# A change to a kernel

A Trainium2 kernel in Tile for eight cores. Each change is traced through the code before it is run; then its result is given, and at the end why.

## The inputs

From the reference program:

~~~python
kernel_name = 'mk_vit_tower_cls_d1_tok_img256_3e24b0'
~~~

The reference program's inputs, by name, type and shape, before any split over the cores:

~~~text
x: bfloat16 [32, 256, 64, 64]
cls_tok: bfloat16 [1, 1, 256]
L0_tok_ln_q_w: bfloat16 [256]
L0_tok_ln_q_b: bfloat16 [256]
L0_tok_Wq: bfloat16 [256, 256]
L0_tok_ln_kv_w: bfloat16 [256]
L0_tok_ln_kv_b: bfloat16 [256]
L0_tok_Wkv: bfloat16 [512, 256]
L0_tok_proj_w: bfloat16 [256, 256]
L0_tok_proj_b: bfloat16 [256]
L0_attn_W_ih: bfloat16 [256, 256]
L0_attn_W_hh: bfloat16 [256, 256]
L0_attn_b_ih: bfloat16 [256]
L0_attn_b_hh: bfloat16 [256]
L0_ffn_router_w: bfloat16 [8, 256]
L0_ffn_w1: bfloat16 [8, 256, 256]
L0_ffn_b1: bfloat16 [8, 256]
L0_ffn_w2: bfloat16 [8, 256, 256]
L0_ffn_b2: bfloat16 [8, 256]
~~~

## The kernel

This version passes the check below.

~~~python
import numpy as np
import concourse.bass as bass
import concourse.tile as tile
from concourse import mybir
AF = mybir.ActivationFunctionType
OP = mybir.AluOpType
AX = mybir.AxisListType
F32 = mybir.dt.float32
BF = mybir.dt.bfloat16
NG = 8
BIG = 1.0e30
def input_shard_spec():
    return {"x": (None, None, ("core_a", "core_b", "hbm"), None)}
def _consts():
    ident = np.eye(128, dtype=np.float32)
    pool = np.zeros((128, 8), np.float32)
    tok = np.arange(128)
    pool[tok, 2 * (tok // 32) + (tok % 8) // 4] = 1.0 / 16
    row = np.arange(128)
    p2 = (row // 8) % 2
    mask_l = np.zeros((128, 128), np.float32)
    mask_l[0, :] = np.where(p2 == 0, -BIG, 0)
    mask_l[1, :] = np.where(p2 == 1, -BIG, 0)
    px2 = (tok % 8) // 4
    mask_r = np.zeros((128, 128), np.float32)
    mask_r[0, :] = px2 != 0
    mask_r[1, :] = px2 != 1
    hm = np.zeros((128, 4), np.float32)
    hm[row, row // 32] = 1.0
    ones2 = np.zeros((128, 128), np.float32)
    ones2[0:2, :] = 1.0
    return np.concatenate([ident, pool, mask_l, mask_r, hm, ones2], axis=1).astype(np.float32)
def kernel(tc, ins, outs):
    nc = tc.nc
    out = outs[0]
    V, S, G, PE = nc.vector, nc.scalar, nc.gpsimd, nc.tensor
    x = ins["x"]
    carr = _consts()
    NCST = carr.shape[1]
    cdram = nc.inline_tensor(carr)
    from contextlib import ExitStack
    with ExitStack() as es:
        const = es.enter_context(tc.sbuf_pool(name="const", bufs=1))
        wrk = es.enter_context(tc.sbuf_pool(name="wrk", bufs=2))
        sml = es.enter_context(tc.sbuf_pool(name="sml", bufs=3))
        ps = es.enter_context(tc.psum_pool(name="ps", bufs=1))
        def mm_ps(shape, dt=F32, tag="mm", bufs=3):
            return ps.tile(shape, dt, name="p_" + tag, tag=tag, bufs=bufs)
        cst = const.tile([128, NCST], BF, name="cst")
        G.dma_start(cst[:], cdram[:, :])
        o = 0
        ident = cst[:, 0:128]
        poolm = cst[:, 128:136]
        mask_l = cst[:, 136:264]
        mask_r = cst[:, 264:392]
        hmask = cst[:, 392:396]
        ones2 = cst[:, 396:524]
        xg = []
        for g in range(NG):
            t = wrk.tile([128, 2, 4, 512], BF, name="x", bufs=3)
            xg.append(t)
        def load_x(g):
            for ch in range(2):
                src = x[4 * g:4 * g + 4, ch * 128:(ch + 1) * 128, :, :].rearrange("i c r w -> c i (r w)")
                nc.sync.dma_start(xg[g][:, ch, :, :], src)
        load_x(0)
        def bload(name, n=128, eng=None):
            t = const.tile([n, 256], BF, name="b_" + name)
            (eng or S).dma_start(t[:], ins[name].partition_broadcast(n) if False else ins[name][:].unsqueeze(0).broadcast_to([n, 256]))
            return t
        wq_n = const.tile([128, 2, 256], BF, name="wq_n")
        S.dma_start(wq_n[:], ins["L0_tok_Wq"][:, :].rearrange("(a p) c -> p a c", p=128))
        wkv_n = const.tile([128, 4, 256], BF, name="wkv_n")
        S.dma_start(wkv_n[:], ins["L0_tok_Wkv"][:, :].rearrange("(a p) c -> p a c", p=128))
        lqw = bload("L0_tok_ln_q_w")
        lqb = bload("L0_tok_ln_q_b")
        lkw = bload("L0_tok_ln_kv_w")
        lkb = bload("L0_tok_ln_kv_b")
        pjb = bload("L0_tok_proj_b")
        pj_n = const.tile([128, 2, 256], BF, name="pj_n")
        S.dma_start(pj_n[:], ins["L0_tok_proj_w"][:, :].rearrange("(a p) c -> p a c", p=128))
        wih_n = const.tile([128, 2, 256], BF, name="wih_n")
        S.dma_start(wih_n[:], ins["L0_attn_W_ih"][:, :].rearrange("(a p) c -> p a c", p=128))
        whh_n = const.tile([128, 2, 256], BF, name="whh_n")
        S.dma_start(whh_n[:], ins["L0_attn_W_hh"][:, :].rearrange("(a p) c -> p a c", p=128))
        brow = const.tile([128, 256], BF, name="brow")
        V.memset(brow[:], 0.0)
        S.dma_start(brow[0:1, :], ins["L0_attn_b_ih"][:].unsqueeze(0))
        S.dma_start(brow[1:2, :], ins["L0_attn_b_hh"][:].unsqueeze(0))
        rw_n = const.tile([8, 256], BF, name="rw_n")
        S.dma_start(rw_n[:], ins["L0_ffn_router_w"][:, :])
        clsb = const.tile([32, 256], BF, name="clsb")
        S.dma_start(clsb[:], ins["cls_tok"][:, :, :].rearrange("a b c -> (a b) c").broadcast_to([32, 256]))
        for g in range(1, NG):
            load_x(g)
        b2p = const.tile([128, 256], BF, name="b2p")
        V.memset(b2p[:], 0.0)
        S.dma_start(b2p[0:8, :], ins["L0_ffn_b2"][:, :])
        b1_n = const.tile([8, 256], BF, name="b1_n")
        S.dma_start(b1_n[:], ins["L0_ffn_b1"][:, :])
        w1 = const.tile([128, 8, 2, 256], BF, name="w1")
        w2 = const.tile([128, 8, 2, 256], BF, name="w2")
        nc.sync.dma_start(w1[:].rearrange("p e a f -> p (e a) f"), ins["L0_ffn_w1"][:, :, :].rearrange("e (a p) f -> p (e a) f", p=128))
        nc.sync.dma_start(w2[:].rearrange("p e a f -> p (e a) f"), ins["L0_ffn_w2"][:, :, :].rearrange("e (a p) f -> p (e a) f", p=128))
        neghalf = const.tile([128, 16], F32, name="neghalf")
        V.memset(neghalf[:], -0.5)
        onescol = const.tile([128, 1], BF, name="onescol")
        V.memset(onescol[:], 1.0 / 256)
        def fold(dst, src, w_b, scale):
            t = wrk.tile([128, 256], F32, name="fold_t")
            V.tensor_tensor(t[:], src, w_b[:], OP.mult)
            s = sml.tile([128, 1], F32, name="fold_s")
            V.tensor_reduce(s[:], t[:], AX.X, OP.add)
            V.tensor_scalar(s[:], s[:], -1.0 / 256, None, OP.mult)
            V.tensor_scalar(dst, t[:], s[:], scale, OP.add, OP.mult)
        def bias_col(dst, src, b_b, scale):
            t = wrk.tile([128, 256], F32, name="fold_t")
            V.tensor_tensor(t[:], src, b_b[:], OP.mult)
            V.tensor_reduce(dst, t[:], AX.X, OP.add)
            if scale != 1.0:
                V.tensor_scalar(dst, dst, scale, None, OP.mult)
        def wtrans(name, src):
            dst = const.tile([128, 2, 256], BF, name=name)
            p = mm_ps([128, 2, 256], BF)
            for a in range(2):
                for ch in range(2):
                    PE.transpose(p[:, ch, a * 128:(a + 1) * 128], src[:, a, ch * 128:(ch + 1) * 128], ident)
            V.tensor_copy(dst[:], p[:])
            return dst
        wq_f = const.tile([128, 2, 256], BF, name="wq_f")
        wk_f = const.tile([128, 2, 256], BF, name="wk_f")
        wv_f = const.tile([128, 2, 256], BF, name="wv_f")
        qb = const.tile([128, 2], F32, name="qb")
        vb = const.tile([128, 2], F32, name="vb")
        for a in range(2):
            fold(wq_f[:, a, :], wq_n[:, a, :], lqw, 1.0 / 16)
            fold(wk_f[:, a, :], wkv_n[:, a, :], lkw, 1.0)
            fold(wv_f[:, a, :], wkv_n[:, 2 + a, :], lkw, 1.0)
            bias_col(qb[:, a:a + 1], wq_n[:, a, :], lqb, 1.0 / 16)
            bias_col(vb[:, a:a + 1], wkv_n[:, 2 + a, :], lkb, 1.0)
        wqT = wtrans("wqT", wq_f)
        wvT = wtrans("wvT", wv_f)
        pjT = wtrans("pjT", pj_n)
        wihT = wtrans("wihT", wih_n)
        whhT = wtrans("whhT", whh_n)
        rwT = const.tile([128, 2, 8], BF, name="rwT")
        b1T = const.tile([128, 2, 8], F32, name="b1T")
        p = mm_ps([128, 4, 8], BF)
        for ch in range(2):
            PE.transpose(p[:, ch, :], rw_n[:, ch * 128:(ch + 1) * 128], ident[0:8, 0:8])
            PE.transpose(p[:, 2 + ch, :], b1_n[:, ch * 128:(ch + 1) * 128], ident[0:8, 0:8])
        V.tensor_copy(rwT[:], p[:, 0:2, :])
        V.tensor_copy(b1T[:], p[:, 2:4, :])
        atx = []
        for i in range(2):
            t = const.tile([128, 16, 64], BF, name=f"atx{i}")
            G.memset(t[:], 0.0)
            atx.append(t)
        cwp = []
        for i in range(2):
            t = const.tile([128, 128], BF, name=f"cwp{i}")
            G.memset(t[:], 0.0)
            cwp.append(t)
        def ln_stats(src, n):
            st = sml.tile([128, 6], F32, name="bnst")
            V.bn_stats(st[:n, :], src)
            mv = sml.tile([128, 2], F32, name="bnmv")
            V.bn_aggr(mv[:n, :], st[:n, :])
            ve = sml.tile([128, 1], F32, name="bnve")
            V.tensor_scalar(ve[:n, :], mv[:n, 1:2], 1e-5, None, OP.add)
            rs = sml.tile([128, 1], F32, name="bnrs")
            G.tensor_tensor(rs[:n, :], ve[:n, :], neghalf[:n, 0:1], OP.pow)
            return mv, rs
        def ln_apply(dst, src, n):
            mv, rs = ln_stats(src, n)
            V.tensor_scalar(dst, src, mv[:n, 0:1], rs[:n, :], OP.subtract, OP.mult)
        def transpose_rows(dst, src, n):
            p = mm_ps([128, 2, 128], BF)
            for ch in range(2):
                PE.transpose(p[:, ch, 0:n], src[:n, ch * 128:(ch + 1) * 128], ident[0:n, 0:n])
            S.copy(dst, p[:, :, 0:n])
        def rnn_pre(xnT, n):
            rp = ps.tile([128, 2, 128], F32, name="p_rnn", tag="rnn", bufs=1)
            first = True
            for oh in range(2):
                PE.matmul(rp[:, oh, 0:n], brow[:, oh * 128:(oh + 1) * 128], ones2[:, 0:n], start=first, stop=False, skip_group_check=True)
                first = False
                for ch in range(2):
                    PE.matmul(rp[:, oh, 0:n], wihT[:, ch, oh * 128:(oh + 1) * 128], xnT[:, ch, 0:n], start=False, stop=False, skip_group_check=True)
            return rp
        def rnn_steps(rp, hT, h_prev, nsteps, w):
            for t in range(nsteps):
                sl = slice(t * w, (t + 1) * w)
                if h_prev is not None:
                    for oh in range(2):
                        for kh in range(2):
                            PE.matmul(rp[:, oh, sl], whhT[:, kh, oh * 128:(oh + 1) * 128], h_prev[:, kh, :], start=False, stop=True, skip_group_check=True)
                S.activation(hT[:, :, sl], rp[:, :, sl], AF.Tanh)
                h_prev = hT[:, :, sl]
            return h_prev
        last_exp = [None]
        def post_rnn(h0, hT, n, ynT_dst, cwt, acc0):
            hp = mm_ps([128, 256], BF)
            for kh in range(2):
                PE.transpose(hp[:n, kh * 128:(kh + 1) * 128], hT[:, kh, 0:n], ident)
            h1 = wrk.tile([128, 256], F32, name="h1")
            V.tensor_tensor(h1[:n, :], hp[:n, :], h0, OP.add)
            yn = wrk.tile([128, 256], BF, name="yn")
            ln_apply(yn[:n, :], h1[:n, :], n)
            G.tensor_tensor(acc0[:n, :], h1[:n, :], yn[:n, :], OP.add)
            transpose_rows(ynT_dst, yn, n)
            lp = mm_ps([128, 8])
            for ch in range(2):
                PE.matmul(lp[:n, :], ynT_dst[:, ch, :], rwT[:, ch, :], start=ch == 0, stop=ch == 1)
            lg = sml.tile([128, 8], F32, name="lg")
            V.tensor_copy(lg[:n, :], lp[:n, :])
            m8 = sml.tile([128, 8], F32, name="m8")
            V.max(m8[:n, :], lg[:n, :])
            d = sml.tile([128, 8], F32, name="lgd")
            V.tensor_scalar(d[:n, :], lg[:n, :], m8[:n, 0:1], None, OP.subtract)
            e = sml.tile([128, 8], F32, name="lge")
            z = sml.tile([128, 1], F32, name="lgz")
            last_exp[0] = S.activation(e[:n, :], d[:n, :], AF.Exp, accum_out=z[:n, :])
            em = sml.tile([128, 8], F32, name="lgem")
            V.scalar_tensor_tensor(em[:n, :], lg[:n, :], m8[:n, 1:2], e[:n, :], OP.is_ge, OP.mult)
            s2 = sml.tile([128, 1], F32, name="lgs2")
            V.tensor_reduce(s2[:n, :], em[:n, :], AX.X, OP.add)
            V.scalar_tensor_tensor(s2[:n, :], z[:n, :], 1e-12, s2[:n, :], OP.mult, OP.max)
            V.reciprocal(s2[:n, :], s2[:n, :])
            V.tensor_scalar(cwt[:n, :], em[:n, :], s2[:n, :], None, OP.mult)
        cls_xn = const.tile([32, 256], BF, name="cls_xn")
        ln_apply(cls_xn[:], clsb[:], 32)
        cls_xnT = const.tile([128, 2, 32], BF, name="cls_xnT")
        transpose_rows(cls_xnT[:], cls_xn, 32)
        rpc = rnn_pre(cls_xnT[:], 32)
        cls_hT = const.tile([128, 2, 32], BF, name="cls_hT")
        rnn_steps(rpc, cls_hT, None, 32, 1)
        ynT = [const.tile([128, 2, 256], BF, name=f"ynT{c}") for c in range(4)]
        cwts = [const.tile([128, 8], F32, name=f"cw{g}") for g in range(NG + 1)]
        accs = [const.tile([128, 256], F32, name=f"acc{g}") for g in range(NG + 1)]
        ynT_cls = const.tile([128, 2, 32], BF, name="ynT_cls")
        post_rnn(clsb[:], cls_hT, 32, ynT_cls[:], cwts[NG], accs[NG])
        h_prev = None
        for g in range(NG):
            X = xg[g]
            def xtile(buf, t, ch):
                return buf[:, ch * 16 + t, :]
            xr = wrk.tile([128, 32, 128], BF, name="xr")
            xin = X[:].rearrange("c a i (p r) -> c (a i p) r", p=2).rearrange("c n (s w) -> c n s w", s=4)
            xou = xr[:].rearrange("c (n b) (k s e) -> c n (b k) s e", b=2, k=4, s=4)
            for n in range(16):
                V.tensor_copy(xou[:, n], xin[:, n].rearrange("c s (q e) -> c q s e", e=8))
            x2 = wrk.tile([128, 32, 128], BF, name="x2")
            for ch in range(2):
                sl = slice(ch * 16, ch * 16 + 16)
                G.tensor_tensor(x2[:, sl, :], xr[:, sl, :], xr[:, sl, :], OP.mult)
            X = xr
            xt = wrk.tile([128, 16, 256], BF, name="xt")
            stp = mm_ps([128, 16, 2])
            rfp = mm_ps([128, 2, 128])
            for q4 in range(4):
                xp = mm_ps([128, 4, 256], BF, tag="xt", bufs=2)
                for tt in range(4):
                    t = q4 * 4 + tt
                    for ch in range(2):
                        PE.transpose(xp[:, tt, ch * 128:(ch + 1) * 128], xtile(X, t, ch), ident)
                V.tensor_copy(xt[:, q4 * 4:(q4 + 1) * 4, :], xp[:])
            for t in range(16):
                for ch in range(2):
                    PE.matmul(rfp[:, ch, t * 8:(t + 1) * 8], xt[:, t, ch * 128:(ch + 1) * 128], poolm, start=(t == 0 and ch == 0), stop=True, skip_group_check=True)
            for t in range(16):
                for ch in range(2):
                    PE.matmul(stp[:, t, 0:1], xtile(X, t, ch), onescol[:], start=(t == 0 and ch == 0), stop=ch == 1, skip_group_check=True)
                for ch in range(2):
                    PE.matmul(stp[:, t, 1:2], xtile(x2, t, ch), onescol[:], start=False, stop=ch == 1, skip_group_check=True)
            sts = sml.tile([128, 16, 2], F32, name="sts")
            V.tensor_copy(sts[:], stp[:])
            msq = sml.tile([128, 16], F32, name="msq")
            V.tensor_tensor(msq[:], sts[:, :, 0], sts[:, :, 0], OP.mult)
            V.scalar_tensor_tensor(msq[:], sts[:, :, 1], 1e-5, msq[:], OP.add, OP.subtract)
            rstd = sml.tile([128, 16], F32, name="rstd")
            G.tensor_tensor(rstd[:], msq[:], neghalf[:], OP.pow)
            rf = wrk.tile([128, 2, 128], BF, name="rf")
            S.copy(rf[:], rfp[:])
            rtp = mm_ps([128, 256], BF)
            for ch in range(2):
                PE.transpose(rtp[:, ch * 128:(ch + 1) * 128], rf[:, ch, :], ident)
            rfb = wrk.tile([128, 256], F32, name="rfb")
            V.tensor_tensor(rfb[:], rtp[:], pjb[:], OP.add)
            _, rq = ln_stats(rtp[:], 128)
            qp = mm_ps([128, 256])
            for ch in range(2):
                PE.matmul(qp[:], rf[:, ch, :], wqT[:, ch, :], start=ch == 0, stop=ch == 1)
            qs = wrk.tile([128, 256], BF, name="qs")
            S.activation(qs[:], qp[:], AF.Copy, scale=rq[:])
            qtp = mm_ps([128, 2, 128], BF)
            for a in range(2):
                PE.transpose(qtp[:, a, :], qs[:, a * 128:(a + 1) * 128], ident)
            T = wrk.tile([128, 2, 128, 8], BF, name="T")
            for a in range(2):
                qblk = wrk.tile([128, 128, 4], BF, name="qblk")
                V.scalar_tensor_tensor(qblk[:], qtp[:, a, :].unsqueeze(2).broadcast_to([128, 128, 4]), qb[:, a:a + 1],
                                       hmask.unsqueeze(1).broadcast_to([128, 128, 4]), OP.add, OP.mult)
                for ch in range(2):
                    tp = mm_ps([128, 128, 4])
                    PE.matmul(tp[:], wk_f[:, a, ch * 128:(ch + 1) * 128], qblk[:], start=True, stop=True)
                    S.copy(T[:, ch, :, a * 4:(a + 1) * 4], tp[:])
            sp = ps.tile([128, 16, 64], F32, name="p_st", tag="st", bufs=1)
            for t in range(16):
                for ch in range(2):
                    PE.matmul(sp[:, t, :], xtile(X, t, ch), T[:, ch, t * 8:(t + 1) * 8, :].rearrange("c p h -> c (p h)"), start=(t % 8 == 0 and ch == 0), stop=ch == 1, skip_group_check=True)
            sc = wrk.tile([128, 16, 16], BF, name="sc")
            for k in range(4):
                r = slice(32 * k, 32 * k + 32)
                V.tensor_tensor(sc[r, :, :], sp[r, :, 16 * k:16 * k + 16], rstd[r, :].unsqueeze(2).broadcast_to([32, 16, 16]), OP.mult)
            sq = mm_ps([128, 2, 128])
            for pk in range(2):
                PE.matmul(sq[:, pk, :], sc[:, pk * 8:(pk + 1) * 8, :].rearrange("p t f -> p (t f)"), ident, start=pk == 0, stop=False, skip_group_check=True)
                PE.matmul(sq[:, pk, :], mask_l, mask_r, start=False, stop=True, skip_group_check=True)
            sqv = sq[:].rearrange("p k (q f) -> p (k q) f", f=32)
            mx = sml.tile([128, 8], F32, name="mx")
            V.tensor_reduce(mx[:], sqv, AX.X, OP.max)
            dd = wrk.tile([128, 8, 32], F32, name="dd")
            V.tensor_tensor(dd[:], sqv, mx[:].unsqueeze(2).broadcast_to([128, 8, 32]), OP.subtract)
            ee = wrk.tile([128, 8, 32], BF, name="ee")
            S.activation(ee[:], dd[:], AF.Exp)
            sm = sml.tile([128, 8], F32, name="sm")
            V.tensor_reduce(sm[:], ee[:], AX.X, OP.add)
            V.reciprocal(sm[:], sm[:])
            aa = wrk.tile([128, 8, 32], BF, name="aa")
            V.tensor_tensor(aa[:], ee[:], sm[:].unsqueeze(2).broadcast_to([128, 8, 32]), OP.mult)
            atp = mm_ps([128, 16, 16], BF)
            for pk in range(2):
                PE.transpose(atp[:, pk * 8:(pk + 1) * 8, :].rearrange("p t f -> p (t f)"), aa[:, pk * 4:(pk + 1) * 4, :].rearrange("p q f -> p (q f)"), ident)
            AT = atx[g % 2]
            for k in range(4):
                r = slice(32 * k, 32 * k + 32)
                V.tensor_tensor(AT[r, :, 16 * k:16 * k + 16], atp[r, :, :], rstd[r, :].unsqueeze(2).broadcast_to([32, 16, 16]), OP.mult)
            z = wrk.tile([128, 2, 8, 128], BF, name="z")
            for ch in range(2):
                for hf in range(2):
                    zp = mm_ps([128, 8, 64])
                    for t8 in range(8):
                        t = hf * 8 + t8
                        PE.matmul(zp[:, t8, :], xt[:, t, ch * 128:(ch + 1) * 128], AT[:, t, :], start=t8 == 0, stop=True, skip_group_check=True)
                    S.copy(z[:, ch, :, hf * 64:(hf + 1) * 64].rearrange("c h p -> c p h"), zp[:].rearrange("c t (p h) -> c (t p) h", h=8))
            op = mm_ps([128, 256])
            for ch in range(2):
                for h in range(8):
                    PE.matmul(op[:, h * 32:(h + 1) * 32], z[:, ch, h, :], wvT[:, ch, h * 32:(h + 1) * 32], start=(ch == 0 and h == 0), stop=ch == 1, skip_group_check=True)
            os_ = wrk.tile([128, 256], BF, name="os")
            S.copy(os_[:], op[:])
            otp = mm_ps([128, 2, 128], BF)
            for a in range(2):
                PE.transpose(otp[:, a, :], os_[:, a * 128:(a + 1) * 128], ident)
            oT = wrk.tile([128, 2, 128], BF, name="oT")
            for a in range(2):
                S.activation(oT[:, a, :], otp[:, a, :], AF.Identity, bias=vb[:, a:a + 1])
            pp = mm_ps([128, 256])
            for a in range(2):
                PE.matmul(pp[:], oT[:, a, :], pjT[:, a, :], start=a == 0, stop=a == 1)
            h0 = wrk.tile([128, 256], F32, name="h0")
            V.tensor_tensor(h0[:], pp[:], rfb[:], OP.add)
            xn = wrk.tile([128, 256], BF, name="xn")
            ln_apply(xn[:], h0[:], 128)
            xnT = wrk.tile([128, 2, 128], BF, name="xnT")
            transpose_rows(xnT[:], xn, 128)
            rp = rnn_pre(xnT[:], 128)
            hT = wrk.tile([128, 2, 128], BF, name="hT")
            h_prev = rnn_steps(rp, hT, h_prev, 4, 32)
            post_rnn(h0[:], hT, 128, ynT[g // 2][:, :, (g % 2) * 128:(g % 2) * 128 + 128], cwts[g], accs[g])
        def ffn(yT, n, tiles):
            hs = wrk.tile([128, 8, 2, 256], BF, name="hs")
            for e in range(8):
                for fh in range(2):
                    hp = mm_ps([128, 256])
                    for ch in range(2):
                        PE.matmul(hp[:, 0:n], w1[:, e, ch, fh * 128:(fh + 1) * 128], yT[:, ch, 0:n], start=ch == 0, stop=ch == 1)
                    ai = S.activation(hs[:, e, fh, 0:n], hp[:, 0:n], AF.Gelu, bias=b1T[:, fh, e:e + 1])
                    tc.add_manual_dep(ai.ins, last_exp[0].ins.name, mybir.DependencyInfo(mybir.DependencyClass.NoSync, mybir.DependencyReason.DATA), reason="act table")
            for (g, o0, m) in tiles:
                cp = cwp[g % 2]
                V.tensor_copy(cp[:m, 0:8], cwts[g][:m, :])
                ctp = mm_ps([128, 128], BF)
                PE.transpose(ctp[:, 0:m], cp[:m, :], ident[:m, :m])
                cT = wrk.tile([128, 128], BF, name="cT")
                S.copy(cT[:, 0:m], ctp[:, 0:m])
                bp = mm_ps([128, 256])
                PE.matmul(bp[:m, :], cT[:, 0:m], b2p[:], start=True, stop=True)
                acc = accs[g]
                V.tensor_tensor(acc[:m, :], bp[:m, :], acc[:m, :], OP.add)
                res = wrk.tile([128, 256], BF, name="res")
                for e in range(8):
                    yp = mm_ps([128, 256], tag="xt", bufs=2)
                    for fh in range(2):
                        PE.matmul(yp[:m, :], hs[:, e, fh, o0:o0 + m], w2[:, e, fh, :], start=fh == 0, stop=fh == 1)
                    dst = res if e == 7 else acc
                    V.scalar_tensor_tensor(dst[:m, :], yp[:m, :], cwts[g][:m, e:e + 1], acc[:m, :], OP.mult, OP.add)
                if g == NG:
                    nc.sync.dma_start(out[:, 0, :], res[:m, :])
                else:
                    every = wrk.tile([128, 8, 256], BF, name="every")
                    with tc.collective(replica_groups=[list(range(8))], shared_outs=[every[:]], sems=1) as cc:
                        (recv,) = cc.sems
                        inc = cc.remote_dma_broadcast_einops(every[:], res[:], remote_sem=recv, repeat="R p f -> S p R f")
                        cc.wait_inc(recv, inc, acquire=[every[:]])
                    for t in range(4):
                        nc.sync.dma_start(out[4 * g + t, 1:257, :].rearrange("(r q) c -> q r c", q=32), every[32 * t:32 * t + 32, :, :])
        ffn(ynT_cls, 32, [(NG, 0, 32)])
        for c in range(4):
            ffn(ynT[c], 256, [(2 * c, 0, 128), (2 * c + 1, 128, 128)])
~~~

## The check

Each version is built for the chip and then run in the instruction-level simulator with its race detector on. The run must end, and the outputs must be finite and agree with the reference within bounds. A version can fail by a data race, a semaphore race, a deadlock, NaN or inf, wrong values, a read of memory that it has not written, or a refusal by the build. The simulator fills memory that was never written with NaN and refuses most reads of bytes that still belong to an earlier tile. Tile gives a tile its slot at its first write; tiles of one tag take their slots in the order in which the code first writes them, while other ready work may be reordered; a deadlock over slots is found when the kernel is built. The race detector takes semaphore waits and drains, with what follows from them, as order. Queue order serves between TensorE's matmuls and transposes, except in the row-tile case below; on another engine it does not order a compute instruction's write after an earlier compute instruction's read, whatever the distance. It also counts as data races, when nothing orders them, two engines on one PSUM bank and 32-partition quadrant, reads included; two matmuls from different row tiles of one tiling mode into one bank and quadrant; and two Pool instructions in which different Q7 cores both read or both write the same 16 partitions, the cores being counted from each operand's start partition. A wait on an engine's compute instruction covers its earlier compute instructions. Most reads of SBUF or PSUM bytes last written under another tensor's name are refused, padding included.

## Change 1, to the kernel above

~~~diff
--- before.py
+++ after.py
@@ -44,7 +44,7 @@
         wrk = es.enter_context(tc.sbuf_pool(name="wrk", bufs=2))
         sml = es.enter_context(tc.sbuf_pool(name="sml", bufs=3))
         ps = es.enter_context(tc.psum_pool(name="ps", bufs=1))
-        def mm_ps(shape, dt=F32, tag="mm", bufs=3):
+        def mm_ps(shape, dt=F32, tag="c", bufs=2):
             return ps.tile(shape, dt, name="p_" + tag, tag=tag, bufs=bufs)
         cst = const.tile([128, NCST], BF, name="cst")
         G.dma_start(cst[:], cdram[:, :])
@@ -127,6 +127,8 @@
                     PE.transpose(p[:, ch, a * 128:(a + 1) * 128], src[:, a, ch * 128:(ch + 1) * 128], ident)
             V.tensor_copy(dst[:], p[:])
             return dst
+        hmf = const.tile([128, 4], F32, name="hmf")
+        V.tensor_copy(hmf[:], hmask)
         wq_f = const.tile([128, 2, 256], BF, name="wq_f")
         wk_f = const.tile([128, 2, 256], BF, name="wk_f")
         wv_f = const.tile([128, 2, 256], BF, name="wv_f")
@@ -140,6 +142,10 @@
             bias_col(vb[:, a:a + 1], wkv_n[:, 2 + a, :], lkb, 1.0)
         wqT = wtrans("wqT", wq_f)
         wvT = wtrans("wvT", wv_f)
+        wk_e = const.tile([128, 2, 4, 256], BF, name="wk_e")
+        for a in range(2):
+            for j in range(4):
+                V.tensor_scalar(wk_e[:, a, j, :], wk_f[:, a, :], hmf[:, j:j + 1], None, OP.mult)
         pjT = wtrans("pjT", pj_n)
         wihT = wtrans("wihT", wih_n)
         whhT = wtrans("whhT", whh_n)
@@ -240,37 +246,44 @@
         accs = [const.tile([128, 256], F32, name=f"acc{g}") for g in range(NG + 1)]
         ynT_cls = const.tile([128, 2, 32], BF, name="ynT_cls")
         post_rnn(clsb[:], cls_hT, 32, ynT_cls[:], cwts[NG], accs[NG])
-        h_prev = None
-        for g in range(NG):
+        state = {"h_prev": None}
+        def xtile(buf, t, ch):
+            return buf[:, ch * 16 + t, :]
+        def stage_a(g, ctx):
             X = xg[g]
-            def xtile(buf, t, ch):
-                return buf[:, ch * 16 + t, :]
-            xr = wrk.tile([128, 32, 128], BF, name="xr")
+            xr = wrk.tile([128, 32, 128], BF, name="xr", bufs=3)
             xin = X[:].rearrange("c a i (p r) -> c (a i p) r", p=2).rearrange("c n (s w) -> c n s w", s=4)
             xou = xr[:].rearrange("c (n b) (k s e) -> c n (b k) s e", b=2, k=4, s=4)
             for n in range(16):
                 V.tensor_copy(xou[:, n], xin[:, n].rearrange("c s (q e) -> c q s e", e=8))
+                if n % 4 == 3:
+                    yield
             x2 = wrk.tile([128, 32, 128], BF, name="x2")
             for ch in range(2):
                 sl = slice(ch * 16, ch * 16 + 16)
                 G.tensor_tensor(x2[:, sl, :], xr[:, sl, :], xr[:, sl, :], OP.mult)
-            X = xr
-            xt = wrk.tile([128, 16, 256], BF, name="xt")
-            stp = mm_ps([128, 16, 2])
-            rfp = mm_ps([128, 2, 128])
+            yield
+            xt = wrk.tile([128, 16, 256], BF, name="xt", bufs=3)
+            rfp = mm_ps([128, 2, 128], tag="ab")
             for q4 in range(4):
                 xp = mm_ps([128, 4, 256], BF, tag="xt", bufs=2)
                 for tt in range(4):
                     t = q4 * 4 + tt
                     for ch in range(2):
-                        PE.transpose(xp[:, tt, ch * 128:(ch + 1) * 128], xtile(X, t, ch), ident)
+                        PE.transpose(xp[:, tt, ch * 128:(ch + 1) * 128], xtile(xr, t, ch), ident)
                 V.tensor_copy(xt[:, q4 * 4:(q4 + 1) * 4, :], xp[:])
+                yield
             for t in range(16):
                 for ch in range(2):
                     PE.matmul(rfp[:, ch, t * 8:(t + 1) * 8], xt[:, t, ch * 128:(ch + 1) * 128], poolm, start=(t == 0 and ch == 0), stop=True, skip_group_check=True)
+            yield
+            rf = wrk.tile([128, 2, 128], BF, name="rf")
+            S.copy(rf[:], rfp[:])
+            yield
+            stp = mm_ps([128, 16, 2], tag="ab")
             for t in range(16):
                 for ch in range(2):
-                    PE.matmul(stp[:, t, 0:1], xtile(X, t, ch), onescol[:], start=(t == 0 and ch == 0), stop=ch == 1, skip_group_check=True)
+                    PE.matmul(stp[:, t, 0:1], xtile(xr, t, ch), onescol[:], start=(t == 0 and ch == 0), stop=ch == 1, skip_group_check=True)
                 for ch in range(2):
                     PE.matmul(stp[:, t, 1:2], xtile(x2, t, ch), onescol[:], start=False, stop=ch == 1, skip_group_check=True)
             sts = sml.tile([128, 16, 2], F32, name="sts")
@@ -278,41 +291,54 @@
             msq = sml.tile([128, 16], F32, name="msq")
             V.tensor_tensor(msq[:], sts[:, :, 0], sts[:, :, 0], OP.mult)
             V.scalar_tensor_tensor(msq[:], sts[:, :, 1], 1e-5, msq[:], OP.add, OP.subtract)
-            rstd = sml.tile([128, 16], F32, name="rstd")
+            rstd = sml.tile([128, 16], F32, name="rstd", bufs=4)
             G.tensor_tensor(rstd[:], msq[:], neghalf[:], OP.pow)
-            rf = wrk.tile([128, 2, 128], BF, name="rf")
-            S.copy(rf[:], rfp[:])
-            rtp = mm_ps([128, 256], BF)
+            ctx.update(xr=xr, xt=xt, rf=rf, rstd=rstd)
+            yield
+        def stage_b(g, ctx):
+            xr, rf, rstd = ctx["xr"], ctx["rf"], ctx["rstd"]
+            rtp = mm_ps([128, 256], BF, tag="ab")
             for ch in range(2):
                 PE.transpose(rtp[:, ch * 128:(ch + 1) * 128], rf[:, ch, :], ident)
-            rfb = wrk.tile([128, 256], F32, name="rfb")
+            rfb = wrk.tile([128, 256], F32, name="rfb", bufs=4)
             V.tensor_tensor(rfb[:], rtp[:], pjb[:], OP.add)
             _, rq = ln_stats(rtp[:], 128)
-            qp = mm_ps([128, 256])
+            yield
+            qp = mm_ps([128, 256], tag="ab")
             for ch in range(2):
                 PE.matmul(qp[:], rf[:, ch, :], wqT[:, ch, :], start=ch == 0, stop=ch == 1)
             qs = wrk.tile([128, 256], BF, name="qs")
             S.activation(qs[:], qp[:], AF.Copy, scale=rq[:])
-            qtp = mm_ps([128, 2, 128], BF)
+            yield
+            qtp = mm_ps([128, 2, 128], BF, tag="ab")
             for a in range(2):
                 PE.transpose(qtp[:, a, :], qs[:, a * 128:(a + 1) * 128], ident)
+            qT = wrk.tile([128, 2, 128], BF, name="qT")
+            for a in range(2):
+                V.tensor_scalar(qT[:, a, :], qtp[:, a, :], qb[:, a:a + 1], None, OP.add)
+            yield
             T = wrk.tile([128, 2, 128, 8], BF, name="T")
             for a in range(2):
-                qblk = wrk.tile([128, 128, 4], BF, name="qblk")
-                V.scalar_tensor_tensor(qblk[:], qtp[:, a, :].unsqueeze(2).broadcast_to([128, 128, 4]), qb[:, a:a + 1],
-                                       hmask.unsqueeze(1).broadcast_to([128, 128, 4]), OP.add, OP.mult)
-                for ch in range(2):
-                    tp = mm_ps([128, 128, 4])
-                    PE.matmul(tp[:], wk_f[:, a, ch * 128:(ch + 1) * 128], qblk[:], start=True, stop=True)
-                    S.copy(T[:, ch, :, a * 4:(a + 1) * 4], tp[:])
-            sp = ps.tile([128, 16, 64], F32, name="p_st", tag="st", bufs=1)
-            for t in range(16):
-                for ch in range(2):
-                    PE.matmul(sp[:, t, :], xtile(X, t, ch), T[:, ch, t * 8:(t + 1) * 8, :].rearrange("c p h -> c (p h)"), start=(t % 8 == 0 and ch == 0), stop=ch == 1, skip_group_check=True)
+                for ch in range(2):
+                    tp = mm_ps([128, 4, 128], tag="ab")
+                    for j in range(4):
+                        PE.matmul(tp[:, j, :], wk_e[:, a, j, ch * 128:(ch + 1) * 128], qT[:, a, :], start=j == 0, stop=True, skip_group_check=True)
+                    S.copy(T[:, ch, :, a * 4:(a + 1) * 4].rearrange("c p h -> c h p"), tp[:])
+                    yield
             sc = wrk.tile([128, 16, 16], BF, name="sc")
-            for k in range(4):
-                r = slice(32 * k, 32 * k + 32)
-                V.tensor_tensor(sc[r, :, :], sp[r, :, 16 * k:16 * k + 16], rstd[r, :].unsqueeze(2).broadcast_to([32, 16, 16]), OP.mult)
+            for hf in range(2):
+                sp = mm_ps([128, 8, 64], tag="st", bufs=1)
+                for t8 in range(8):
+                    t = hf * 8 + t8
+                    for ch in range(2):
+                        PE.matmul(sp[:, t8, :], xtile(xr, t, ch), T[:, ch, t * 8:(t + 1) * 8, :].rearrange("c p h -> c (p h)"), start=(t8 == 0 and ch == 0), stop=ch == 1, skip_group_check=True)
+                for k in range(4):
+                    r = slice(32 * k, 32 * k + 32)
+                    V.tensor_tensor(sc[r, hf * 8:hf * 8 + 8, :], sp[r, :, 16 * k:16 * k + 16], rstd[r, hf * 8:hf * 8 + 8].unsqueeze(2).broadcast_to([32, 8, 16]), OP.mult)
+                yield
+            ctx.update(sc=sc, rfb=rfb)
+        def stage_c(g, ctx):
+            xt, sc, rstd, rfb = ctx["xt"], ctx["sc"], ctx["rstd"], ctx["rfb"]
             sq = mm_ps([128, 2, 128])
             for pk in range(2):
                 PE.matmul(sq[:, pk, :], sc[:, pk * 8:(pk + 1) * 8, :].rearrange("p t f -> p (t f)"), ident, start=pk == 0, stop=False, skip_group_check=True)
@@ -322,13 +348,16 @@
             V.tensor_reduce(mx[:], sqv, AX.X, OP.max)
             dd = wrk.tile([128, 8, 32], F32, name="dd")
             V.tensor_tensor(dd[:], sqv, mx[:].unsqueeze(2).broadcast_to([128, 8, 32]), OP.subtract)
+            yield
             ee = wrk.tile([128, 8, 32], BF, name="ee")
-            S.activation(ee[:], dd[:], AF.Exp)
+            last_exp[0] = S.activation(ee[:], dd[:], AF.Exp)
+            yield
             sm = sml.tile([128, 8], F32, name="sm")
             V.tensor_reduce(sm[:], ee[:], AX.X, OP.add)
             V.reciprocal(sm[:], sm[:])
             aa = wrk.tile([128, 8, 32], BF, name="aa")
             V.tensor_tensor(aa[:], ee[:], sm[:].unsqueeze(2).broadcast_to([128, 8, 32]), OP.mult)
+            yield
             atp = mm_ps([128, 16, 16], BF)
             for pk in range(2):
                 PE.transpose(atp[:, pk * 8:(pk + 1) * 8, :].rearrange("p t f -> p (t f)"), aa[:, pk * 4:(pk + 1) * 4, :].rearrange("p q f -> p (q f)"), ident)
@@ -336,6 +365,7 @@
             for k in range(4):
                 r = slice(32 * k, 32 * k + 32)
                 V.tensor_tensor(AT[r, :, 16 * k:16 * k + 16], atp[r, :, :], rstd[r, :].unsqueeze(2).broadcast_to([32, 16, 16]), OP.mult)
+            yield
             z = wrk.tile([128, 2, 8, 128], BF, name="z")
             for ch in range(2):
                 for hf in range(2):
@@ -344,36 +374,70 @@
                         t = hf * 8 + t8
                         PE.matmul(zp[:, t8, :], xt[:, t, ch * 128:(ch + 1) * 128], AT[:, t, :], start=t8 == 0, stop=True, skip_group_check=True)
                     S.copy(z[:, ch, :, hf * 64:(hf + 1) * 64].rearrange("c h p -> c p h"), zp[:].rearrange("c t (p h) -> c (t p) h", h=8))
+                    yield
             op = mm_ps([128, 256])
             for ch in range(2):
                 for h in range(8):
                     PE.matmul(op[:, h * 32:(h + 1) * 32], z[:, ch, h, :], wvT[:, ch, h * 32:(h + 1) * 32], start=(ch == 0 and h == 0), stop=ch == 1, skip_group_check=True)
             os_ = wrk.tile([128, 256], BF, name="os")
             S.copy(os_[:], op[:])
+            yield
             otp = mm_ps([128, 2, 128], BF)
             for a in range(2):
                 PE.transpose(otp[:, a, :], os_[:, a * 128:(a + 1) * 128], ident)
             oT = wrk.tile([128, 2, 128], BF, name="oT")
             for a in range(2):
                 S.activation(oT[:, a, :], otp[:, a, :], AF.Identity, bias=vb[:, a:a + 1])
+            yield
             pp = mm_ps([128, 256])
             for a in range(2):
                 PE.matmul(pp[:], oT[:, a, :], pjT[:, a, :], start=a == 0, stop=a == 1)
             h0 = wrk.tile([128, 256], F32, name="h0")
             V.tensor_tensor(h0[:], pp[:], rfb[:], OP.add)
+            ctx.update(h0=h0)
+            yield
+        def stage_d(g, ctx):
+            h0 = ctx["h0"]
             xn = wrk.tile([128, 256], BF, name="xn")
             ln_apply(xn[:], h0[:], 128)
+            yield
             xnT = wrk.tile([128, 2, 128], BF, name="xnT")
             transpose_rows(xnT[:], xn, 128)
             rp = rnn_pre(xnT[:], 128)
+            yield
             hT = wrk.tile([128, 2, 128], BF, name="hT")
-            h_prev = rnn_steps(rp, hT, h_prev, 4, 32)
+            hp = state["h_prev"]
+            for t in range(4):
+                sl = slice(t * 32, (t + 1) * 32)
+                if hp is not None:
+                    for oh in range(2):
+                        for kh in range(2):
+                            PE.matmul(rp[:, oh, sl], whhT[:, kh, oh * 128:(oh + 1) * 128], hp[:, kh, :], start=False, stop=True, skip_group_check=True)
+                S.activation(hT[:, :, sl], rp[:, :, sl], AF.Tanh)
+                hp = hT[:, :, sl]
+                yield
+            state["h_prev"] = hp
             post_rnn(h0[:], hT, 128, ynT[g // 2][:, :, (g % 2) * 128:(g % 2) * 128 + 128], cwts[g], accs[g])
+            yield
+        stages = [stage_a, stage_b, stage_c, stage_d]
+        ctxs = [dict() for _ in range(NG)]
+        for step in range(NG + 3):
+            live = []
+            for k in (3, 2, 1, 0):
+                g = step - k
+                if 0 <= g < NG:
+                    live.append(stages[k](g, ctxs[g]))
+            while live:
+                for it in list(live):
+                    try:
+                        next(it)
+                    except StopIteration:
+                        live.remove(it)
         def ffn(yT, n, tiles):
-            hs = wrk.tile([128, 8, 2, 256], BF, name="hs")
+            hs = wrk.tile([128, 8, 2, 256], BF, name="hs", bufs=1)
             for e in range(8):
                 for fh in range(2):
-                    hp = mm_ps([128, 256])
+                    hp = mm_ps([128, 256], tag="ab")
                     for ch in range(2):
                         PE.matmul(hp[:, 0:n], w1[:, e, ch, fh * 128:(fh + 1) * 128], yT[:, ch, 0:n], start=ch == 0, stop=ch == 1)
                     ai = S.activation(hs[:, e, fh, 0:n], hp[:, 0:n], AF.Gelu, bias=b1T[:, fh, e:e + 1])
~~~

### Trace

1. The diff in order.
- `mm_ps` default becomes tag "c", bufs=2 (was "mm", 3).
- `hmf` [128,4] F32 is a copy of `hmask`. `wk_e` [128,2,4,256] BF is eight head-masked copies of `wk_f`.
- The group loop becomes generators `stage_a`..`stage_d`. `xr` and `xt` get 3 buffers, `rstd` and `rfb` 4. PSUM tag "ab" serves `rfp`, `stp`, `rtp`, `qp`, `qtp` and `tp`.
- `qblk` goes, `qT` arrives, `tp` becomes [128,4,128], and `sp` becomes two [128,8,64] halves under tag "st", bufs=1.
- `stage_c` also sets `last_exp`. `stage_d` holds the RNN steps inline, and a round-robin driver runs the stages.
- In `ffn`, `hs` gets bufs=1 and `hp` moves to "ab".

2. PSUM banks. "c" has 2, "ab" 2, "xt" 2, "st" 1 and "rnn" 1, which makes 8. Among the largest tiles are `tp` at 4·128·4 = 2048 B, `sp` at 8·64·4 = 2048 B and `zp` at 2048 B, each exactly one bank. The old `p_st` took two banks, so the old sum was 3+2+2+1 = 8 as well. It fits.

3. SBUF bytes per partition, rounded up to 32. Consts:
- `cst` 1056, `wq_n` 1024, `wkv_n` 2048, five broadcast rows 2560, `pj_n`/`wih_n`/`whh_n` 3072.
- Five 512 B rows 2560, `w1`+`w2` 16384, `neghalf`/`onescol`/`hmf` 128, three folds 3072, `qb`/`vb` 64.
- Five transposed weights 5120, `wk_e` 4096, `rwT`/`b1T` 96, `atx` 4096, `cwp` 512, cls tiles 768.
- `ynT` 4096, `cw` 288, `acc` 9216, `ynT_cls` 128.
The sum is 60384.

4. `wrk`: `x` 24576, `fold_t` 2048, `xr` 24576, `x2` 16384, `xt` 24576, `rf` 1024, `rfb` 4096, `qs` 1024, `qT` 1024, `T` 8192, `sc` 1024, `dd` 2048, `ee` 1024, `aa` 1024, `z` 8192, `os` 1024, `oT` 1024, `h0` 2048, `xn` 1024, `xnT` 1024, `hT` 1024, `h1` 2048, `yn` 1024, `hs` 8192, `cT` 512, `res` 1024, `every` 8192. The sum is 148992. `sml` is 14 small tags at 96 B, `sts` 384, `msq` 192 and `rstd` 256, which is 2176. The total is 211552. The Trainium skill's SBUF page gives about 208 KiB usable after the descriptor scratch, 212992 B, leaving 1440 B. Tight, but it fits; a small hidden reservation is the only doubt.

5. Do the "ab" slots deadlock? The driver order in a round is d, c, b, a. In `stage_a`, `rfp` is written in one slice, and `S.copy(rf[:], rfp[:])` frees it in the next. Between those two, b runs one slice, for example a `tp` that is written and copied before its own `yield`. At most two "ab" tiles are live in code order. `rtp`, `qp`, `qtp`, `tp` and `stp` are each read out before the following yield. Every slot wait therefore points to an earlier release in code order, so no cycle can form.

6. Tag "c". `sq` is last read by the `dd` subtraction before its yield. `atp`, each `zp`, `op`, `otp` and `pp` are consumed in their own slices. In `post_rnn`, `hp` ends at `h1`, then `p` ends at `S.copy`, then `lp` at `lg`. One is live at a time, with two slots. "st": half 0 is read by four `V.tensor_tensor` before half 1 is written. "rnn": `rp` stays live across yields, but only one `stage_d` runs per step.

7. SBUF lifetimes over steps s.
- `xt(s)` is written at step s while c(s-2) still reads `xt(s-2)`: s, s-1 and s-2 make 3 with bufs=3. `xt(3)` needs `xt(0)` free, and c(0) ended in step 2.
- `xr` needs 2 and has 3. `rstd` spans 3 steps and has 4 slots. `rfb` needs 2 and has 4.
- `rf(2)` is first written in step 2, while its slot's holder `rf(0)` was last read by b(0) in step 1; 2 suffice.
- `sc(g+1)` is written while c(g) reads `sc(g)`: 2 suffice. `h0(2)` is written by c(2) at step 4, and d(0) finished with `h0(0)` at step 3.
- `hT(g)` feeds d(g+1) through `state["h_prev"]`: 2 suffice. The last steps 8, 9 and 10 only drain stages.

8. `rq` crosses a yield: `_, rq = ln_stats(rtp[:], 128)` and then, one round later, `scale=rq[:]`. The tag "bnrs" has 3 slots. d's first `ln_apply` lies in the round that writes `rq`, before it; d's second round has no `ln_stats`. No slot is stolen.

9. Contexts. `stage_a` runs `ctx.update` before its final yield. `stage_b` runs it after the last yield, on the `next` that raises StopIteration, still inside `while live`. Consumers start a step later, so every key exists.

10. The new score arithmetic. Before, row p contributed `wk_f[p,c]·(q+qb)·hmask[p,j]`. Now `wk_e[:, a, j, :]` holds `wk_f·hmf[:, j]` and `qT` holds q+qb. The mask is 0 or 1, so the bf16 roundings are the same. `tp[c,j,p]` is copied into `T[:, ch, :, a*4:(a+1)*4].rearrange("c p h -> c h p")`, and the axes match.

11. Written-bits for `tp`. j=0 has `start=True`, which clears the bank's bits; j=1..3 use `start=False` on disjoint columns, find clear bits and overwrite. That is the PSUM page's idiom of one `first_mm` per bank and quadrant. `sp` with `t8 == 0 and ch == 0` does the same per half, and ch=1 accumulates. `rfp` and `stp` no longer start back to back, but each owns its bank.

12. Operands. `hmf` and `qb` are F32 [128,1] scalars. The `qT` instruction reads PSUM once and writes SBUF. `sc[r, hf*8:hf*8+8, :]`, `sp[r]` and `rstd[r]` start in one quadrant, shape [32,8,16]. No Pool instruction gains a PSUM operand or a shifted start partition. `hmf` is written from `cst` before `wk_e` reads it, and `wk_f` is folded before.

13. Does persistent `atx[g % 2]` race between groups? The AT writes of c(g+2) follow the `zp` matmuls of c(g) in code, on the same tile, so the tracked write-after-read waits on them. The zero columns outside the diagonal blocks stay from the memset.

14. `ffn`. `last_exp` ends as the Exp of `post_rnn` for g=7, since step 10 holds only d(7); every Gelu follows it in code, so the added edge points backward. `hs` with one slot makes each Gelu phase wait for the previous `yp` matmuls, which precede it in code. The collective block is untouched.

15. Weighing. No certain fault was found. The riskiest accesses are `xt` held over three steps, closed by `bufs=3` with c(s-3) ending in step s-1, and the SBUF total, closed by `hs` at `bufs=1` with 1440 B left. The forecast is that the version passes.

Verdict before the run: it passes the check (chance of passing: 86 in 100).

### Result

The version passed the check.

## Why change 1 passed

A near version was refused by the build:

~~~text
ValueError: Not enough space for pool "wrk" with 153.5 kb per partition, max_allocated=0 in MemoryType.SB. There was 148.875 kb per partition left
Pool allocated at kernel.py:52
~~~

From that version to this one:

~~~diff
--- before.py
+++ after.py
@@ -435,5 +435,5 @@
                         live.remove(it)
         def ffn(yT, n, tiles):
-            hs = wrk.tile([128, 8, 2, 256], BF, name="hs")
+            hs = wrk.tile([128, 8, 2, 256], BF, name="hs", bufs=1)
             for e in range(8):
                 for fh in range(2):
~~~

The tightest place is SBUF. In the main, the change adds a third slot to `xr` and `xt` (8192 B each), two slots to `rfb` (2048 B) and `qT` (1024 B), drops `qblk` (2048 B), and adds `wk_e` (4096 B) in `const`. These come to 21504 B net, and `hs = wrk.tile([128, 8, 2, 256], BF, name="hs", bufs=1)` gives back 8192 B of it.

The near version left `hs` at the pool's two slots, so `wrk` came to 157184 B, exactly the 153.5 kb of the message, against 148.875 kb (152448 B) left. With one slot it is 148992 B, or 145.5 kb. That leaves 3456 B, of which `sml` takes 2176. The rule is the builder's, stated by the message.

One slot is safe, since every read of `hs` by the `yp` matmuls precedes the next `ffn` call's writes in code. Tile makes those writes wait, at a cost in overlap only.

The other risk is lifetime across yields: `xt(g)` is written in step g and last read by `stage_c` in step g+2, so three slots suffice, as `bufs=3` gives. PSUM sums to 2+2+2+1+1 = 8 banks.

On a chip. No chip run of this version is shown, and a pass in the simulator leaves that open.

The trace in hindsight. The forecast was right. Steps 3 and 4 decided it: the `wrk` sum of 148992 B agrees exactly with the message less one `hs` slot.

Step 4's "leaving 1440 B", repeated in step 15, is false: 152448 − 148992 − 2176 = 1280 B. The message's figure lies 160 B below 212992 − 60384, and no printed line says what takes them.

Step 5's "b runs one slice, for example a `tp`" is false: `rfp` is written in `stage_a`'s tenth slice, while `stage_b` writes its last `tp` in its seventh and ends on its tenth `next`, before `rfp` in that round. The no-deadlock conclusion stands.

The pass settles the doubt over a small reservation.

To carry over. When software pipelining adds tile buffers, total every pool in bytes with its slot counts, and for a tile handed from stage to stage under a tag of its own count slots from the step that first writes it to the step that last reads it.
